# A change to a kernel

A Trainium2 kernel in raw Bass for eight cores. Each change is traced through the code before it is run; then its result is given, and at the end why.

## The inputs

From the reference program:

~~~python
kernel_name = 'mk_dlrm_tower_d1_rec_r8_3e640b'
~~~

The reference program's inputs, by name, type and shape, before any split over the cores:

~~~text
dense_ctx: float32 [2048, 16]
ids: int32 [2048, 32]
tbl_0: float32 [1250, 64]
tbl_1: float32 [1250, 64]
tbl_2: float32 [1000, 64]
tbl_3: float32 [12500, 64]
tbl_4: float32 [125000, 64]
tbl_5: float32 [1250, 64]
tbl_6: float32 [1000, 64]
tbl_7: float32 [1250, 64]
tbl_8: float32 [1250, 64]
tbl_9: float32 [125000, 64]
tbl_10: float32 [1000, 64]
tbl_11: float32 [12500, 64]
tbl_12: float32 [1000, 64]
tbl_13: float32 [1000, 64]
tbl_14: float32 [125000, 64]
tbl_15: float32 [1000, 64]
tbl_16: float32 [1000, 64]
tbl_17: float32 [12500, 64]
tbl_18: float32 [1250, 64]
tbl_19: float32 [1000, 64]
tbl_20: float32 [12500, 64]
tbl_21: float32 [1000, 64]
tbl_22: float32 [1250, 64]
tbl_23: float32 [1000, 64]
tbl_24: float32 [1000, 64]
tbl_25: float32 [1000, 64]
tbl_26: float32 [1250, 64]
tbl_27: float32 [1250, 64]
tbl_28: float32 [12500, 64]
tbl_29: float32 [12500, 64]
tbl_30: float32 [1000, 64]
tbl_31: float32 [1000, 64]
W_top1: float32 [512, 512]
b_top1: float32 [512]
W_top2: float32 [512, 256]
b_top2: float32 [256]
W_top3: float32 [256, 1]
L0_rec_kernel: float32 [64, 496, 64]
~~~

## The kernel

This version passes the check below. Lines that stand in the diff are not repeated here, as marked.

~~~python
from contextlib import ExitStack
import numpy as np
# ... lines 3 to 9 stand in the diff
ACT = mybir.ActivationFunctionType
CORES = 8
BATCH, FIELDS, DIM, DENSE = 2048, 32, 64, 16
H1, H2 = 512, 256
N = BATCH // CORES
# ... lines 15 to 34 stand in the diff
LOOKUP_PARTITIONS = LOOKUP_ROWS // LOOKUP_CHUNKS
ORDER = [f for f in range(FIELDS) if all(f not in pair for pair in LOOKUP_FIELDS.values())]
for phase, pair in LOOKUP_FIELDS.items():
    ORDER[2 * phase:2 * phase] = pair
# ... lines 39 to 130 stand in the diff
            return ctx.enter_context(nc.sbuf_tensor(name, shape, dt))
        def psum(name, shape):
# ... lines 133 to 165 stand in the diff
        e_ps = psum("e_ps", [128, 2, N])
        h1_ps = psum("h1_ps", [128, 2, N])
        ident_loaded = sem("ident_loaded")
        sel_loaded = sem("sel_loaded")
        idx_loaded = sem("idx_loaded")
# ... lines 171 to 191 stand in the diff
        pool_multiplied = sem("pool_multiplied")
        items_summed = sem("items_summed")
        z_stored = sem("z_stored")
        h1_formed = sem("h1_formed")
        h1_stored = sem("h1_stored")
        h2_formed = sem("h2_formed")
        h2_stored = sem("h2_stored")
# ... lines 199 to 206 stand in the diff
            return prod[:, i // 2 % (PROD_SLOTS // 2), :, i % 2, :]
# ... lines 208 to 322 stand in the diff
                pe.wait_ge(lookups_loaded[n], 2 * 16)
                for j in range(LOOKUP_CHUNKS):
                    pe.wait_ge(one_hot_ready, n * LOOKUP_CHUNKS + j + 1)
                    for field, here in enumerate(HALVES):
                        last = nc.tensor.matmul(e_out(p)[here], looked_in[:, n, field, j],
                                                one_hot[:, n, j, field],
# ... lines 329 to 389 stand in the diff
            def h1_step(n, b, starts):
                return nc.tensor.matmul(h1_out(n), w1_sb[:, b, n * 128:(n + 1) * 128], z_sb[:, b, :],
                                        start=starts and b == 0 and n % 2 == 0,
                                        stop=b == Z_BLOCKS - 1 and n % 2 == 1)
# ... lines 394 to 412 stand in the diff
                    for n in range(H1_BLOCKS):
                        last = h1_step(n, b, False)
# ... lines 415 to 538 stand in the diff
                     ).then_inc(h1_stored, 1)
            for j in range(H2_BLOCKS):
                act.wait_ge(h2_formed, j + 1)
                relu(h2_sb[:, j, :], t_ps[:, 0, 2 * j, :], b2_sb[:, j:j + 1]).then_inc(h2_stored, 1)
            act.wait_ge(y_formed, 1)
            nc.scalar.copy(y_sb[:], t_ps[0:1, 1, 0, :]).then_inc(y_stored, 1)
            act.wait_ge(y_stored, 1)
            act.dma_start(y_out, y_sb[:]).then_inc(y_written, 16)
            act.wait_ge(y_written, 16)
def kernel(**inputs):
    from concourse.bass_utils import run_bass_kernel_spmd
    nc = bass.Bass("TRN2", target_bir_lowering=False)
    repeated, per_core = {}, {}
    def declare(name, shape, dtype):
        return nc.dram_tensor(name, shape, mybir.dt.from_np(dtype), kind="ExternalInput").ap()
    def give(name, array):
        repeated[name] = np.ascontiguousarray(array)
        return declare(name, array.shape, array.dtype)
    def give_split(name, array):
        per_core[name] = np.ascontiguousarray(array)
        return declare(name, array.shape[1:], array.dtype)
    ordered = np.asarray(inputs["ids"])[:, ORDER]
    ids = ordered.reshape(CORES, SUBS, 128, FIELDS)
    ids = give_split("ids_in", ids.transpose(0, 2, 3, 1).reshape(CORES, 128, FIELDS * SUBS))
    wanted = ordered[:, [2 * p + field for p in LOOKUP_PHASES for field in range(2)]]
# ... lines 564 to 594 stand in the diff
~~~

## The check

Each version is built for the chip and then run in the instruction-level simulator with its race detector on. The run must end, and the outputs must be finite and agree with the reference within bounds. A version can fail by a data race, a semaphore race, a deadlock, NaN or inf, wrong values, a read of memory that it has not written, or a refusal by the build. The simulator fills memory that was never written with NaN and refuses most reads of bytes that still belong to an earlier tile. The race detector takes semaphore waits and drains, with what follows from them, as order. Queue order serves between TensorE's matmuls and transposes, except in the row-tile case below; on another engine it does not order a compute instruction's write after an earlier compute instruction's read, whatever the distance. It also counts as data races, when nothing orders them, two engines on one PSUM bank and 32-partition quadrant, reads included; two matmuls from different row tiles of one tiling mode into one bank and quadrant; and two Pool instructions in which different Q7 cores both read or both write the same 16 partitions, the cores being counted from each operand's start partition. A wait on an engine's compute instruction covers its earlier compute instructions. Most reads of SBUF or PSUM bytes last written under another tensor's name are refused, padding included.

## Change 1, to the kernel above

~~~diff
--- before.py
+++ after.py
@@ -3,7 +3,6 @@
 import concourse.bass as bass
 from concourse import mybir
 F32 = mybir.dt.float32
-F32R = mybir.dt.float32r
 I32 = mybir.dt.int32
 U32 = mybir.dt.uint32
 ALU = mybir.AluOpType
@@ -15,20 +14,11 @@
 SUBS = N // 128
 PAIRS = FIELDS * (FIELDS - 1) // 2
 PHASES = FIELDS // 2
-Z_ROWS_ALL = PAIRS + DENSE
-Z_BLOCKS = Z_ROWS_ALL // 128
+Z_BLOCKS = (PAIRS + DENSE) // 128
+Z_BANKS = Z_BLOCKS // 2
 H1_BLOCKS, H2_BLOCKS = H1 // 128, H2 // 128
-PIECE = 1024
-LOAD = 2 * PIECE
-K_COLS = PAIRS * DIM
-K_LOADS = -(-K_COLS // LOAD)
-LAST_WIDTH = (K_COLS - (K_LOADS - 1) * LOAD) // 2
-STAGE_SLOTS = 8
-MOVING_SLOTS = 4
 T_SLOTS = 2
 PROD_SLOTS = 8
-RAW_SLOTS, LO_SLOTS = 4, 3
-K_SLOTS = 8
 LOOKUP_FIELDS = {0: (2, 6), 2: (10, 12)}
 LOOKUP_PHASES = list(LOOKUP_FIELDS)
 LOOKUP_ROWS, LOOKUP_CHUNKS = 1000, 8
@@ -39,92 +29,66 @@
 def pair_row(r, c):
     r, c = sorted((ORDER[r], ORDER[c]))
     return r * (FIELDS - 1) - r * (r - 1) // 2 + c - r - 1
+def units_in_order():
+    units = []
+    for m in range(1, PHASES):
+        left = list(range(m))
+        if len(units) % 2:
+            units.append((m, left.pop(min(1, m - 1))))
+        if len(left) % 2:
+            left = left[1:] + left[:1] if left[0] == 0 else left
+        units += [(m, k) for k in left]
+    return units
+UNITS = units_in_order()
+TAILS = PHASES // 2
+K_COLS = len(UNITS) * 2 * DIM
+def unit_col(m, k):
+    return (m * (m - 1) // 2 + k) * 2 * DIM
+def tail_col(t):
+    return K_COLS + t * DIM
 def plan():
-    k_order, at = [], {}
-    for m in range(PHASES):
-        if m % 2:
-            for n in (m - 1, m):
-                at[(2 * n, 2 * n + 1)] = len(k_order) * DIM
-                k_order.append((2 * n, 2 * n + 1))
-        for k in ([m - 1] if m % 2 else []) + list(range(m - m % 2)):
-            for c in (2 * m, 2 * m + 1):
-                for r in (2 * k, 2 * k + 1):
-                    at[(r, c)] = len(k_order) * DIM
-                    k_order.append((r, c))
-    items = []
-    for m in range(PHASES):
-        if m % 2:
-            chunks = [(at[(2 * m - 2, c)], 2 * DIM, c) for c in (2 * m, 2 * m + 1)]
-            chunks += [(at[(2 * n, 2 * n + 1)], DIM, 2 * n + 1) for n in (m - 1, m)]
-            items.append({"m": m, "k": m - 1, "tail": m // 2, "chunks": chunks})
-        for k in range(0, m - 1, 2):
-            chunks = [(at[(2 * kk, c)], 2 * DIM, c) for kk in (k, k + 1) for c in (2 * m, 2 * m + 1)]
-            items.append({"m": m, "k": k, "tail": None, "chunks": chunks})
-    z_rows = [None] * Z_ROWS_ALL
-    per_bank = 2 * len(items) // Z_BLOCKS
-    for i, item in enumerate(items):
-        bank, s = divmod(i, per_bank)
-        for q, (_, columns, c) in enumerate(item["chunks"]):
-            row = 128 * (2 * bank + s % 2) + 32 * q + 2 * (s // 2)
-            if columns == DIM:
-                z_rows[row] = pair_row(c - 1, c)
-                z_rows[row + 1] = PAIRS + 2 * item["tail"] + q - 2
+    items = [(b[0], (a, b), None) for a, b in zip(UNITS[::2], UNITS[1::2])]
+    half = max(i for i, item in enumerate(items) if item[0] <= PHASES // 2 - 1) + 1
+    items.insert(half, (PHASES // 2 - 1, None, 0))
+    items.append((PHASES - 1, None, 1))
+    z_rows = [None] * (Z_BLOCKS * 128)
+    for i, (_, units, group) in enumerate(items):
+        bank, place = divmod(i // 2, 16)
+        for q in range(4):
+            row = 128 * (2 * bank + i % 2) + 32 * q + 2 * place
+            if units is None:
+                t = 4 * group + q
+                z_rows[row] = pair_row(4 * t, 4 * t + 1)
+                z_rows[row + 1] = pair_row(4 * t + 2, 4 * t + 3)
             else:
-                k = item["k"] + (q // 2 if item["tail"] is None else 0)
+                m, k = units[q % 2]
+                c = 2 * m + q // 2
                 z_rows[row] = pair_row(2 * k, c)
                 z_rows[row + 1] = pair_row(2 * k + 1, c)
-    assert sorted(z_rows) == list(range(Z_ROWS_ALL))
-    return k_order, items, z_rows
+    for j in range(2):
+        for q in range(4):
+            for e in range(2):
+                z_rows[128 * (2 + j) + 32 * q + 30 + e] = PAIRS + 8 * j + 2 * q + e
+    assert sorted(z_rows) == list(range(PAIRS + DENSE))
+    return items, z_rows
 HALVES = (slice(0, 64), slice(64, 128))
-K_ORDER, ITEM_LIST, Z_ROWS = plan()
+ITEM_LIST, Z_ROWS = plan()
 ITEMS = len(ITEM_LIST)
-Z_BANKS = Z_BLOCKS // 2
-ITEMS_PER_BANK = ITEMS // Z_BANKS
-LAST_ITEM = [max(i for i, x in enumerate(ITEM_LIST) if m in {c // 2 for _, _, c in x["chunks"]})
-             for m in range(PHASES)]
-LOADS_OF = [sorted({col // LOAD for col, _, _ in x["chunks"]}) for x in ITEM_LIST]
-LAST_ITEM_OF_LOAD = [max(i for i in range(ITEMS) if load in LOADS_OF[i]) for load in range(K_LOADS)]
-TENSOR_STEPS = """
-    T1 U2 T2 T3 F0 U4 T4 U4 T5 U2 F1 F2 U4 F3 T6 S0 F4 F5 S2 F6 T7 F7 S4 F8 F9 T8 S6 F10 F11 S8 F12
-    F13 T9 S10 F14 T10 F15 S12 F16 F17 S14 F18 F19 S16 T11 F20 T12 F21 S18 F22 F23 S20 F24 F25 S22
-    F26 F27 T13 T14 S24 F28 F29 S26 F30 F31 S28 F32 F33 S30 F34 F35 T15 S32 F36 F37 S34 F38 F39 S36
-    F40 F41 S38 F42 F43 H F44 F45 S40 F46 F47 S42 F48 F49 S44 F50 F51 S46 F52 F53 S48 F54 F55 S50
-    F56 F57 S52 F58 F59 S54 F60 F61 S56 F62 F63 S58 S60 S62
-"""
-VECTOR_STEPS = """
-    O4 O5 K0 E0 O6 O7 E1 K1 K2 M0 E2 E3 E4 M1 E5 M2 M3 E6 M4 K3 M5 M6 M7 E7 M8 M9 E8 M10 M11 K4 M12
-    K5 M13 M14 E9 M15 E10 M16 M17 K6 M18 M19 M20 M21 E11 M22 M23 K7 M25 E12 M26 M27 E13 M28 M29 M30
-    M31 E14 M33 M34 M35 E15 M36 M37 M38 M39 K11 M41 M42 M43 M44 M46 M47 M48 M49 M50 M51 M53 M54 M55
-    M56 M58 M59 M60 M61 M62 M63
-"""
-SCALAR_STEPS = """
-    K0 K1 E0 E1 L0 K2 L1 E2 E3 E4 L2 L3 E5 E6 K3 E7 K4 E8 K5 E9 E10 K6 E11 E12 K7 P24 K8 E13 K9 E14
-    P32 K10 Z0 E15 K11 P40 K12 P45 K13 K14 P52 K15 P57 Z1
-"""
-SYNC_STEPS = """
-    R2 P0 P1 P2 D4 R3 D5 R4 D6 P3 R5 D7 W D8 P4 P5 R6 D9 D10 P6 R7 D11 R8 P7 D12 R9 D13 P8 R10 P9
-    D14 R11 P10 D15 R12 P11 R13 P12 R14 P13 P14 R15 P15
-"""
-POOL_STEPS = """
-    M24 K8 K9 M32 K10 M40 K12 M45 K13 K14 M52 K15 M57
-"""
-POOL_ITEMS = [24, 32, 40, 45, 52, 57]
-EARLY = 4
-def vector_items(i):
+FIRST_ITEM = [min(i for i, x in enumerate(ITEM_LIST) if x[0] >= m) for m in range(PHASES)]
+POOL_ITEMS = [34, 38, 42, 46, 50, 54]
+H_AT = 50
+def transpose_before(item):
+    return [p for p in range(1, PHASES)
+            if max(0, FIRST_ITEM[p] - (0 if p < 5 else 1 if p < 7 else 3 if p < 11 else 6)) == item]
+def by_vector(i):
     return i + 1 - sum(j <= i for j in POOL_ITEMS)
-def wait_multiplied(engine, i, by_vector, by_pool):
+def wait_multiplied(engine, i, vector_sem, pool_sem):
     if i in POOL_ITEMS:
-        engine.wait_ge(by_pool, POOL_ITEMS.index(i) + 1)
+        engine.wait_ge(pool_sem, POOL_ITEMS.index(i) + 1)
     else:
-        engine.wait_ge(by_vector, vector_items(i))
-def uppers(p):
-    return 4 * min(p, EARLY) + 2 * max(0, p - EARLY)
-def placed_with(p):
-    return 2 * sum(x >= EARLY for x in range(p % MOVING_SLOTS, p + 1, MOVING_SLOTS))
-def steps(order):
-    return [(step[0], int(step[1:] or 0)) for step in order.split()]
-def dlrm_tower(nc, ids, lookup_ids, lookup_rows, tables, kernel, w1, b1, w2, b2, w3, dense, sel_in,
-               ident_in, y_out):
+        engine.wait_ge(vector_sem, by_vector(i))
+def dlrm_tower(nc, ids, lookup_ids, lookup_rows, tables, k_phases, k_tails, w1, b1, w2, b2, w3, dense,
+               sel_in, ident_in, y_out):
     ctx = ExitStack()
     with ctx:
         def sb(name, shape, dt=F32):
@@ -133,33 +97,29 @@
             return ctx.enter_context(nc.psum_tensor(name, shape, F32))
         def sem(name):
             return ctx.enter_context(nc.semaphore(name))
-        k_raw = sb("k_raw", [128, RAW_SLOTS, PIECE])
-        k_lo = sb("k_lo", [128, LO_SLOTS, PIECE], F32R)
-        k_split = sb("k_split", [128, K_SLOTS, LOAD], F32R)
+        k_sb = sb("k_sb", [128, K_COLS + TAILS * DIM])
         idx = sb("idx", [128, PHASES * 2 * SUBS], I32)
         wanted = sb("wanted", [LOOKUP_PARTITIONS, len(LOOKUP_PHASES), 2, N], I32)
         row_of = sb("row_of", [LOOKUP_PARTITIONS, LOOKUP_CHUNKS])
-        stage = sb("stage", [128, STAGE_SLOTS, SUBS, 2, DIM])
+        stage = sb("stage", [128, PHASES, SUBS, 2, DIM])
+        looked_in = sb("looked_in", [LOOKUP_PARTITIONS, len(LOOKUP_PHASES), 2, LOOKUP_CHUNKS, DIM])
         e_t = sb("e_t", [128, PHASES, N])
-        moving = sb("moving", [128, MOVING_SLOTS, 2, 2, N], F32R)
+        e_tail = sb("e_tail", [128, TAILS, N])
         prod = sb("prod", [128, PROD_SLOTS // 2, 4, 2, N])
         one_hot = prod[0:LOOKUP_PARTITIONS].rearrange("p a q j n -> p (a q j) n").rearrange(
             "p (l c f) n -> p l c f n", c=LOOKUP_CHUNKS, f=2)
         t_sb = sb("t_sb", [128, 4, N])
-        lone = sb("lone", [DIM + 1, PHASES, N])
         w1_sb = sb("w1_sb", [128, Z_BLOCKS, H1])
-        looked_in = w1_sb[0:LOOKUP_PARTITIONS].rearrange("p b (x d) -> p (b x) d", d=DIM).rearrange(
-            "p (l f c) d -> p l f c d", f=2, c=LOOKUP_CHUNKS)
         w2_sb = sb("w2_sb", [128, H1_BLOCKS, H2])
         w3_sb = sb("w3_sb", [128, H2_BLOCKS])
         b1_sb = sb("b1_sb", [128, H1_BLOCKS])
         b2_sb = sb("b2_sb", [128, H2_BLOCKS])
         z_sb = sb("z_sb", [128, Z_BLOCKS, N])
-        layers = stage.rearrange("p a s f d -> p (a s f d)").rearrange("p (b n) -> p b n", n=N)
-        h1_sb = layers[:, 0:H1_BLOCKS]
-        h2_sb = layers[:, H1_BLOCKS:H1_BLOCKS + H2_BLOCKS]
+        dense_sb = sb("dense_sb", [128, 2, N])
+        h1_sb = sb("h1_sb", [128, H1_BLOCKS, N])
+        h2_sb = sb("h2_sb", [128, H2_BLOCKS, N])
         y_sb = sb("y_sb", [1, N])
-        sel = sb("sel", [128, 94])
+        sel = sb("sel", [128, 62])
         ident = sb("ident", [128, 128])
         t_ps = psum("t_ps", [128, T_SLOTS, 4, N])
         z_ps = psum("z_ps", [128, Z_BANKS, 2, N])
@@ -171,21 +131,14 @@
         wanted_loaded = sem("wanted_loaded")
         lookups_loaded = [sem(f"lookups_loaded{p}") for p in LOOKUP_PHASES]
         one_hot_ready = sem("one_hot_ready")
+        k_loaded = [sem(f"k_loaded{m}") for m in range(PHASES)]
+        dense_zeroed = sem("dense_zeroed")
+        dense_loaded = sem("dense_loaded")
         mlp_weights_loaded = sem("mlp_weights_loaded")
-        raw_loaded = [sem(f"raw_loaded{s}") for s in range(RAW_SLOTS)]
-        hi_rounded = sem("hi_rounded")
-        hi_placed = sem("hi_placed")
-        lo_formed = [sem(f"lo_formed{s}") for s in range(LO_SLOTS)]
-        lo_placed = [sem(f"lo_placed{s}") for s in range(LO_SLOTS)]
-        gathered = [sem(f"gathered{s}") for s in range(STAGE_SLOTS)]
-        slots_granted = sem("slots_granted")
+        gathered = [sem(f"gathered{p}") for p in range(PHASES)]
         transposed = sem("transposed")
         e_t_ready = sem("e_t_ready")
-        e_upper_ready = sem("e_upper_ready")
-        e_lower_ready = sem("e_lower_ready")
-        e_copied = sem("e_copied")
-        e_placed = [sem(f"e_placed{s}") for s in range(MOVING_SLOTS)]
-        dense_loaded = sem("dense_loaded")
+        e_tail_ready = sem("e_tail_ready")
         items_formed = sem("items_formed")
         items_multiplied = sem("items_multiplied")
         items_copied = sem("items_copied")
@@ -199,8 +152,6 @@
         y_formed = sem("y_formed")
         y_stored = sem("y_stored")
         y_written = sem("y_written")
-        def width(load):
-            return PIECE if load < K_LOADS - 1 else LAST_WIDTH
         def e_out(p):
             return (e_ps, h1_ps)[p % 2][:, 0, :]
         def prod_slot(i):
@@ -208,115 +159,74 @@
         def by_pairs(chunks):
             return chunks.rearrange("p (a b) n -> p a b n", b=2)
         def rows_of(i):
-            k = ITEM_LIST[i]["k"]
-            return e_t[:, k:k + 2, :].unsqueeze(2).to_broadcast([128, 2, 2, N])
-        def wait_lower(engine, load):
-            engine.wait_ge(lo_formed[load % LO_SLOTS], load // LO_SLOTS + 1)
-        def split_k(engine, compute, load):
-            if load >= LO_SLOTS:
-                engine.wait_ge(lo_placed[load % LO_SLOTS], load // LO_SLOTS * 32)
-            engine.wait_ge(hi_rounded, load + 1)
-            compute.tensor_tensor(
-                k_lo[:, load % LO_SLOTS, 0:width(load)], k_raw[:, load % RAW_SLOTS, 0:width(load)],
-                k_split[:, load % K_SLOTS, 0:width(load)], ALU.subtract
-            ).then_inc(lo_formed[load % LO_SLOTS], 1)
+            _, units, group = ITEM_LIST[i]
+            if units is None:
+                return by_pairs(e_tail[:, 4 * group:4 * group + 4, :])
+            first, second = units[0][1], units[1][1]
+            return e_t[:, first:second + 1:second - first, :].unsqueeze(1).to_broadcast([128, 2, 2, N])
         block = ctx.enter_context(nc.Block())
         @block.gpsimd
         def _(pool):
+            nc.gpsimd.memset(dense_sb[:], 0.0).then_inc(dense_zeroed, 1)
             pool.wait_ge(idx_loaded, 16)
             for p in range(PHASES):
                 if p in LOOKUP_PHASES:
                     continue
-                if p >= STAGE_SLOTS:
-                    pool.wait_ge(transposed, p - STAGE_SLOTS + 1)
-                pool.sem_inc(slots_granted, 1)
                 for field in range(2):
                     for sub in range(SUBS):
                         column = (p * 2 + field) * SUBS + sub
                         pool.indirect_dma_start(
-                            stage[:, p % STAGE_SLOTS, sub, field, :], None,
-                            tables[2 * p + field],
+                            stage[:, p, sub, field, :], None, tables[2 * p + field],
                             bass.IndirectOffsetOnAxis(
                                 ap=idx[:, column:column + 1].bitcast(U32), axis=0),
-                        ).then_inc(gathered[p % STAGE_SLOTS], 16)
-            def multiply(i):
-                pool.wait_ge(items_summed, i - PROD_SLOTS + 1)
-                pool.wait_ge(items_copied, POOL_ITEMS.index(i) + 1)
+                        ).then_inc(gathered[p], 16)
+            for n, i in enumerate(POOL_ITEMS):
+                pool.wait_ge(items_summed, i // 2 * 2 - PROD_SLOTS + 2)
+                pool.wait_ge(items_copied, n + 1)
                 nc.gpsimd.tensor_tensor(
                     by_pairs(prod_slot(i)), by_pairs(t_sb[:]), rows_of(i), ALU.mult
                 ).then_inc(pool_multiplied, 1)
-            for step, n in steps(POOL_STEPS):
-                if step == "M":
-                    multiply(n)
-                else:
-                    split_k(pool, nc.gpsimd, n)
         @block.sync
         def _(sp):
-            def place_embeddings(p):
-                sp.wait_ge(e_lower_ready, 2 * (p + 1))
-                for field, here in enumerate(HALVES):
-                    parts = moving[:, p % MOVING_SLOTS, field].bitcast(F32)
-                    sp.dma_start(parts[HALVES[1 - field]], parts[here]
-                                 ).then_inc(e_placed[p % MOVING_SLOTS], 16)
-            def load_raw(load):
-                slot = load % RAW_SLOTS
-                if load > 1:
-                    sp.wait_ge(raw_loaded[(load - 1) % RAW_SLOTS], ((load - 1) // RAW_SLOTS + 1) * 16)
-                if load >= RAW_SLOTS:
-                    sp.wait_ge(hi_placed, load - RAW_SLOTS + 1)
-                    wait_lower(sp, load - RAW_SLOTS)
-                sp.dma_start(k_raw[:, slot, 0:width(load)], kernel[load, :, 0:width(load)]
-                             ).then_inc(raw_loaded[slot], 16)
-            def place_lower(load):
-                wait_lower(sp, load)
-                for piece in range(2):
-                    to = k_split[HALVES[1 - piece], load % K_SLOTS,
-                                 piece * width(load):(piece + 1) * width(load)]
-                    source = k_lo[HALVES[piece], load % LO_SLOTS, 0:width(load)]
-                    sp.dma_start(to.bitcast(F32), source.bitcast(F32)
-                                 ).then_inc(lo_placed[load % LO_SLOTS], 16)
             def load_tables(n):
                 for field in range(2):
                     sp.dma_start(looked_in[:, n, field], tables[2 * LOOKUP_PHASES[n] + field].rearrange(
                         "(p j) d -> p j d", j=LOOKUP_CHUNKS)).then_inc(lookups_loaded[n], 16)
-            def load_weights():
-                sp.wait_ge(transposed, LOOKUP_PHASES[-1] + 1)
-                for to, source in ((w1_sb, w1), (w2_sb, w2), (w3_sb, w3), (b1_sb, b1), (b2_sb, b2)):
-                    sp.dma_start(to[:], source).then_inc(mlp_weights_loaded, 16)
+            def load_k(m):
+                sp.dma_start(k_sb[:, unit_col(m, 0):unit_col(m, m)], k_phases[m]
+                             ).then_inc(k_loaded[m], 16)
             sp.dma_start(idx[:], ids).then_inc(idx_loaded, 16)
+            sp.dma_start(row_of[:], lookup_rows).then_inc(wanted_loaded, 16)
             sp.dma_start(wanted.rearrange("p l f n -> p (l f) n"), lookup_ids.unsqueeze(0).to_broadcast(
                 [LOOKUP_PARTITIONS, 2 * len(LOOKUP_PHASES), N])).then_inc(wanted_loaded, 16)
-            sp.dma_start(row_of[:], lookup_rows).then_inc(wanted_loaded, 16)
             load_tables(0)
-            load_raw(0)
-            load_raw(1)
             sp.dma_start(ident[:], ident_in).then_inc(ident_loaded, 16)
+            load_tables(1)
+            for m in range(1, 5):
+                load_k(m)
             sp.dma_start(sel[:], sel_in).then_inc(sel_loaded, 16)
-            sp.dma_start(lone[DIM:DIM + 1], dense).then_inc(dense_loaded, 16)
-            load_tables(1)
-            for step, n in steps(SYNC_STEPS):
-                if step == "R":
-                    load_raw(n)
-                elif step == "P":
-                    place_lower(n)
-                elif step == "D":
-                    place_embeddings(n)
-                else:
-                    load_weights()
+            sp.wait_ge(dense_zeroed, 1)
+            for q in range(4):
+                sp.dma_start(dense_sb[32 * q + 30:32 * q + 32], dense[q]).then_inc(dense_loaded, 16)
+            for m in range(5, 8):
+                load_k(m)
+            sp.dma_start(k_sb[:, K_COLS:], k_tails).then_inc(k_loaded[0], 16)
+            for m in range(8, PHASES):
+                load_k(m)
+            for to, source in ((w1_sb, w1), (w2_sb, w2), (w3_sb, w3), (b1_sb, b1), (b2_sb, b2)):
+                sp.dma_start(to[:], source).then_inc(mlp_weights_loaded, 16)
         @block.tensor
         def _(pe):
             def transpose_phase(p):
                 if p > 1:
-                    pe.wait_ge(e_upper_ready, uppers(p - 1))
+                    pe.wait_ge(e_tail_ready, p - 1)
                 if p in LOOKUP_PHASES:
                     look_up(p)
                     return
-                slot = p % STAGE_SLOTS
-                gathers = sum(x not in LOOKUP_PHASES for x in range(slot, p + 1, STAGE_SLOTS))
-                pe.wait_ge(gathered[slot], gathers * 2 * SUBS * 16)
+                pe.wait_ge(gathered[p], 2 * SUBS * 16)
                 for sub in range(SUBS):
                     last = nc.tensor.transpose(e_out(p)[:, sub * 128:(sub + 1) * 128],
-                                               stage[:, slot, sub].rearrange("p f d -> p (f d)"), ident[:])
+                                               stage[:, p, sub].rearrange("p f d -> p (f d)"), ident[:])
                 last.then_inc(transposed, 1)
             def look_up(p):
                 n = LOOKUP_PHASES.index(p)
@@ -329,61 +239,41 @@
                                                 start=j == 0, stop=j == LOOKUP_CHUNKS - 1)
                 last.then_inc(transposed, 1)
             def form(i):
-                item = ITEM_LIST[i]
-                for load in LOADS_OF[i]:
-                    pe.wait_ge(hi_placed, load + 1)
-                    pe.wait_ge(lo_placed[load % LO_SLOTS], (load // LO_SLOTS + 1) * 32)
-                m = item["m"]
-                if m < EARLY:
-                    pe.wait_ge(e_copied, m + 1)
-                else:
-                    pe.wait_ge(e_placed[m % MOVING_SLOTS], placed_with(m) * 16)
+                phase, units, group = ITEM_LIST[i]
+                slot = i % T_SLOTS
+                pe.wait_ge(e_t_ready, phase + 1)
                 if i >= T_SLOTS:
                     wait_multiplied(pe, i - T_SLOTS, items_multiplied, items_copied)
-                for q, (col, columns, c) in enumerate(item["chunks"]):
-                    load, at = divmod(col, LOAD)
-                    for part in range(2):
-                        last = nc.tensor.matmul(
-                            t_ps[0:columns, i % T_SLOTS, q, :],
-                            k_split[:, load % K_SLOTS, at:at + columns],
-                            moving[:, (c // 2) % MOVING_SLOTS, c % 2, part, :],
-                            start=(part == 0), stop=(part == 1))
+                if units is None:
+                    pe.wait_ge(k_loaded[0], 16)
+                    for q in range(4):
+                        t = 4 * group + q
+                        col = tail_col(t)
+                        for odd, here in enumerate(HALVES):
+                            rows, m = HALVES[1 - odd], 2 * t + odd
+                            last = nc.tensor.matmul(t_ps[here, slot, q, :], k_sb[rows, col:col + DIM],
+                                                    e_t[rows, m, :], start=q % 2 == 0, stop=q % 2 == 1)
+                else:
+                    for m in sorted({m for m, _ in units}):
+                        pe.wait_ge(k_loaded[m], 16)
+                    for b, (m, k) in enumerate(units):
+                        col = unit_col(m, k)
+                        for a, rows in enumerate(HALVES):
+                            last = nc.tensor.matmul(t_ps[:, slot, 2 * a + b, :],
+                                                    k_sb[rows, col:col + 2 * DIM], e_t[rows, m, :],
+                                                    start=b == 0, stop=b == 1)
                 last.then_inc(items_formed, 1)
             def sum_two(i):
                 if i == 0:
                     pe.wait_ge(sel_loaded, 16)
-                    pe.wait_ge(dense_loaded, 16)
-                bank, s = divmod(i, ITEMS_PER_BANK)
-                selector = slice(30 - s, 62 - s)
-                start, stop = s == 0, s == ITEMS_PER_BANK - 2
+                bank, place = divmod(i // 2, 16)
+                selector = sel[:, 30 - 2 * place:62 - 2 * place]
                 two = prod[:, i // 2 % (PROD_SLOTS // 2)]
-                if i == ITEMS - 2:
-                    for j in range(2):
-                        wait_multiplied(pe, i + j, items_multiplied, pool_multiplied)
-                        for q in range(4):
-                            last = nc.tensor.matmul(z_ps[32 * q:32 * q + 32, bank, j], sel[:, selector],
-                                                    two[:, q, j], start=False, stop=j == 1)
-                    last.then_inc(items_summed, 2)
-                    return
                 for j in range(2):
                     wait_multiplied(pe, i + j, items_multiplied, pool_multiplied)
-                tails = [ITEM_LIST[i + j]["tail"] for j in range(2)]
                 for q in range(4):
-                    if q < 2 or tails == [None, None]:
-                        last = nc.tensor.matmul(z_ps[32 * q:32 * q + 32, bank], sel[:, selector],
-                                                two[:, q], start=start, stop=stop)
-                        continue
-                    out = z_ps[32 * q:32 * q + 32, bank]
-                    if start:
-                        nc.tensor.matmul(out.rearrange("p j (a n) -> p (j a) n", n=128), sel[:, 62:94],
-                                         ident[:].unsqueeze(1).to_broadcast([128, 2 * SUBS, 128]),
-                                         start=True, stop=False)
-                    for j, tail in enumerate(tails):
-                        rows, source = 128, two[:, q, j, :]
-                        if tail is not None:
-                            rows, source = DIM + 1, lone[:, 2 * tail + q - 2, :]
-                        last = nc.tensor.matmul(out[:, j, :], sel[0:rows, selector], source,
-                                                start=False, stop=stop and j == 1)
+                    last = nc.tensor.matmul(z_ps[32 * q:32 * q + 32, bank], selector, two[:, q],
+                                            start=place == 0, stop=place == 15 or i == ITEMS - 2)
                 last.then_inc(items_summed, 2)
             def h1_out(n):
                 return (h1_ps, e_ps)[n // 2][:, n % 2, :]
@@ -394,19 +284,10 @@
             def h1_first_half():
                 pe.wait_ge(mlp_weights_loaded, 5 * 16)
                 pe.wait_ge(z_stored, 2)
-                pe.wait_ge(e_upper_ready, uppers(PHASES))
+                pe.wait_ge(e_tail_ready, PHASES)
                 for n in range(H1_BLOCKS):
                     for b in range(Z_BLOCKS // 2):
                         h1_step(n, b, True)
-            def h2_out(j):
-                return t_ps[:, 0, 2 * j, :]
-            def h2_step(b):
-                pe.wait_ge(h1_stored, b + 1)
-                for j in range(H2_BLOCKS):
-                    last = nc.tensor.matmul(h2_out(j), w2_sb[:, b, j * 128:(j + 1) * 128],
-                                            h1_sb[:, b, :], start=b == 0, stop=b == H1_BLOCKS - 1)
-                    if b == H1_BLOCKS - 1:
-                        last.then_inc(h2_formed, 1)
             def mlp_end():
                 for b in range(Z_BLOCKS // 2, Z_BLOCKS):
                     pe.wait_ge(z_stored, b + 1)
@@ -415,124 +296,84 @@
                         if b == Z_BLOCKS - 1 and n % 2:
                             last.then_inc(h1_formed, 2)
                 for b in range(H1_BLOCKS):
-                    h2_step(b)
+                    pe.wait_ge(h1_stored, b + 1)
+                    for j in range(H2_BLOCKS):
+                        last = nc.tensor.matmul(t_ps[:, 0, 2 * j, :], w2_sb[:, b, j * 128:(j + 1) * 128],
+                                                h1_sb[:, b, :], start=b == 0, stop=b == H1_BLOCKS - 1)
+                        if b == H1_BLOCKS - 1:
+                            last.then_inc(h2_formed, 1)
                 for j in range(H2_BLOCKS):
                     pe.wait_ge(h2_stored, j + 1)
                     last = nc.tensor.matmul(t_ps[0:1, 1, 0, :], w3_sb[:, j:j + 1], h2_sb[:, j, :],
                                             start=j == 0, stop=j == H2_BLOCKS - 1)
                 last.then_inc(y_formed, 1)
-            def keep_warm(matmuls):
-                for _ in range(matmuls):
-                    nc.tensor.matmul(z_ps[:, 1, 0, 0:128], ident[:], ident[:], start=True, stop=True)
             look_up(0)
             pe.wait_ge(ident_loaded, 16)
-            for step, n in steps(TENSOR_STEPS):
-                if step == "T":
-                    transpose_phase(n)
-                elif step == "F":
-                    form(n)
-                elif step == "S":
-                    sum_two(n)
-                elif step == "U":
-                    keep_warm(n)
-                else:
+            for i in range(ITEMS):
+                for p in transpose_before(i):
+                    transpose_phase(p)
+                if i == H_AT:
                     h1_first_half()
+                form(i)
+                if i % 2 and i > 1:
+                    sum_two(i - 3)
+            sum_two(ITEMS - 2)
             mlp_end()
         @block.vector
         def _(dve):
-            def e_lower(p):
-                for field, here in enumerate(HALVES):
-                    dve.wait_ge(e_upper_ready, uppers(p) + field + 1)
-                    parts = moving[here, p % MOVING_SLOTS, field]
-                    nc.vector.tensor_tensor(parts[:, 1, :], e_t[here, p, :], parts[:, 0, :],
-                                            ALU.subtract).then_inc(e_lower_ready, 1)
             def multiply(i):
-                item = ITEM_LIST[i]
-                k, slot, target = item["k"], i % T_SLOTS, prod_slot(i)
                 if i >= PROD_SLOTS:
-                    dve.wait_ge(items_summed, i - PROD_SLOTS + 1)
-                dve.wait_ge(e_t_ready, item["m"] + 1)
+                    dve.wait_ge(items_summed, i // 2 * 2 - PROD_SLOTS + 2)
+                if ITEM_LIST[i][1] is None:
+                    dve.wait_ge(e_tail_ready, ITEM_LIST[i][0] + 1)
+                else:
+                    dve.wait_ge(e_t_ready, ITEM_LIST[i][0] + 1)
                 dve.wait_ge(items_formed, i + 1)
-                if item["tail"] is None:
-                    nc.vector.tensor_tensor(
-                        by_pairs(target), by_pairs(t_ps[:, slot]), rows_of(i), ALU.mult
-                    ).then_inc(items_multiplied, 1)
-                else:
-                    nc.vector.tensor_tensor(
-                        target[:, 0:2, :], t_ps[:, slot, 0:2, :],
-                        e_t[:, k:k + 1, :].to_broadcast([128, 2, N]), ALU.mult)
-                    nc.vector.tensor_tensor(
-                        lone[0:DIM, k:k + 2, :], t_ps[0:DIM, slot, 2:4, :], e_t[0:DIM, k:k + 2, :],
-                        ALU.mult).then_inc(items_multiplied, 1)
-            def want(n):
-                n, part = divmod(n, LOOKUP_CHUNKS // 2)
-                for j in (2 * part, 2 * part + 1):
+                nc.vector.tensor_tensor(
+                    by_pairs(prod_slot(i)), by_pairs(t_ps[:, i % T_SLOTS]), rows_of(i), ALU.mult
+                ).then_inc(items_multiplied, 1)
+            dve.wait_ge(wanted_loaded, 2 * 16)
+            for n in range(len(LOOKUP_PHASES)):
+                for j in range(LOOKUP_CHUNKS):
                     for field in range(2):
                         last = nc.vector.tensor_scalar(one_hot[:, n, j, field], wanted[:, n, field],
                                                        row_of[:, j:j + 1], None, ALU.is_equal)
                     last.then_inc(one_hot_ready, 1)
-            dve.wait_ge(wanted_loaded, 2 * 16)
-            for part in range(LOOKUP_CHUNKS // 2):
-                want(part)
-            for step, n in steps(VECTOR_STEPS):
-                if step == "E":
-                    e_lower(n)
-                elif step == "K":
-                    split_k(dve, nc.vector, n)
-                elif step == "O":
-                    want(n)
-                else:
-                    multiply(n)
+            for i in range(ITEMS):
+                if i not in POOL_ITEMS:
+                    multiply(i)
+            dve.wait_ge(dense_loaded, 4 * 16)
+            dve.wait_ge(items_summed, ITEMS)
+            for j in range(2):
+                nc.vector.tensor_tensor(z_sb[:, 2 + j, :], z_ps[:, 1, j, :], dense_sb[:, j, :], ALU.add
+                                        ).then_inc(z_stored, 1)
         @block.scalar
         def _(act):
-            def split_k(load):
-                act.wait_ge(raw_loaded[load % RAW_SLOTS], (load // RAW_SLOTS + 1) * 16)
-                if load >= K_SLOTS:
-                    act.wait_ge(items_formed, LAST_ITEM_OF_LOAD[load - K_SLOTS] + 1)
-                raw, first, second = (k_raw[:, load % RAW_SLOTS, 0:width(load)], slice(0, width(load)),
-                                      slice(width(load), 2 * width(load)))
-                nc.scalar.copy(k_split[:, load % K_SLOTS, first], raw).then_inc(hi_rounded, 1)
-                nc.scalar.copy(k_split[HALVES[1], load % K_SLOTS, second], raw[HALVES[1]]
-                               ).then_inc(hi_placed, 1)
-            def e_upper(p):
+            def copy_phase(p):
                 act.wait_ge(transposed, p + 1)
                 nc.scalar.copy(e_t[:, p, :], e_out(p)).then_inc(e_t_ready, 1)
-                if p >= MOVING_SLOTS:
-                    act.wait_ge(items_formed, LAST_ITEM[p - MOVING_SLOTS] + 1)
-                for across in range(2 if p < EARLY else 1):
-                    for field, here in enumerate(HALVES):
-                        there = HALVES[field ^ across]
-                        nc.scalar.copy(moving[there, p % MOVING_SLOTS, field, 0, :], e_out(p)[here]
-                                       ).then_inc(e_upper_ready, 1)
-            def copy_lower(p):
-                for field, here in enumerate(HALVES):
-                    act.wait_ge(e_lower_ready, 2 * p + field + 1)
-                    last = nc.scalar.copy(moving[HALVES[1 - field], p % MOVING_SLOTS, field, 1, :],
-                                          moving[here, p % MOVING_SLOTS, field, 1, :])
-                last.then_inc(e_copied, 1)
+                here = HALVES[p % 2]
+                nc.scalar.copy(e_tail[here, p // 2, :], e_out(p)[here]).then_inc(e_tail_ready, 1)
             def copy_item(i):
                 n = POOL_ITEMS.index(i)
                 act.wait_ge(items_formed, i + 1)
                 if n > 0:
                     act.wait_ge(pool_multiplied, n)
                 nc.scalar.copy(t_sb[:], t_ps[:, i % T_SLOTS]).then_inc(items_copied, 1)
+            def store_first_bank():
+                act.wait_ge(items_summed, 32)
+                for j in range(2):
+                    nc.scalar.copy(z_sb[:, j, :], z_ps[:, 0, j]).then_inc(z_stored, 1)
             def relu(to, source, bias):
                 return nc.scalar.activation(to, source, ACT.Relu, bias=bias)
-            def store_z(bank):
-                act.wait_ge(items_summed, (bank + 1) * ITEMS_PER_BANK)
-                for j in range(2):
-                    nc.scalar.copy(z_sb[:, 2 * bank + j, :], z_ps[:, bank, j]).then_inc(z_stored, 1)
-            for step, n in steps(SCALAR_STEPS):
-                if step == "E":
-                    e_upper(n)
-                elif step == "L":
-                    copy_lower(n)
-                elif step == "K":
-                    split_k(n)
-                elif step == "P":
-                    copy_item(n)
-                else:
-                    store_z(n)
+            copy_phase(0)
+            for i in range(ITEMS):
+                for p in transpose_before(i):
+                    copy_phase(p)
+                if i in POOL_ITEMS:
+                    copy_item(i)
+                if i == 35:
+                    store_first_bank()
             for n in range(H1_BLOCKS):
                 act.wait_ge(h1_formed, n + 1)
                 relu(h1_sb[:, n, :], (h1_ps, e_ps)[n // 2][:, n % 2, :], b1_sb[:, n:n + 1]
@@ -564,31 +405,32 @@
     wanted = give_split("lookup_ids_in", wanted.reshape(CORES, N, -1).transpose(0, 2, 1))
     rows = np.arange(LOOKUP_ROWS, dtype=np.float32).reshape(LOOKUP_PARTITIONS, LOOKUP_CHUNKS)
     rows = give("lookup_rows_in", rows)
-    dense = np.asarray(inputs["dense_ctx"]).reshape(CORES, N, DENSE // 2, 2)
-    dense = give_split("dense_in", dense.transpose(0, 2, 3, 1).reshape(CORES, 1, DENSE, N))
+    dense = np.asarray(inputs["dense_ctx"]).reshape(CORES, N, 2, 4, 2)
+    dense = give_split("dense_in", dense.transpose(0, 3, 4, 2, 1))
     tables = [give(f"table_{f}", np.asarray(inputs[f"tbl_{f}"])) for f in ORDER]
     k = np.asarray(inputs["L0_rec_kernel"])
-    k = np.concatenate([k[:, pair_row(r, c), :] if ORDER[r] < ORDER[c] else k[:, pair_row(r, c), :].T
-                        for r, c in K_ORDER], axis=1)
-    loads = np.zeros((K_LOADS, 2, DIM, PIECE), k.dtype)
-    for load in range(K_LOADS):
-        width = PIECE if load < K_LOADS - 1 else LAST_WIDTH
-        for piece in range(2):
-            start = load * LOAD + piece * width
-            loads[load, piece, :, :width] = k[:, start:start + width]
-    k = give("kernel_in", loads.reshape(K_LOADS, 128, PIECE))
+    def weights(r, c):
+        pair = k[:, pair_row(r, c), :]
+        return pair if ORDER[r] < ORDER[c] else pair.T
+    k_phases = [None]
+    for m in range(1, PHASES):
+        halves = [np.concatenate([weights(r, c) for r in range(2 * m)], axis=1) for c in (2 * m, 2 * m + 1)]
+        k_phases.append(give(f"k{m}_in", np.concatenate(halves)))
+    k_tails = give("k_tails_in", np.concatenate(
+        [np.concatenate([weights(4 * t + 3, 4 * t + 2) for t in range(TAILS)], axis=1),
+         np.concatenate([weights(4 * t, 4 * t + 1) for t in range(TAILS)], axis=1)]))
     w1 = give("w1_in", np.asarray(inputs["W_top1"])[Z_ROWS].reshape(Z_BLOCKS, 128, H1).transpose(1, 0, 2))
     b1 = give("b1_in", np.asarray(inputs["b_top1"]).reshape(H1_BLOCKS, 128).T)
     w2 = give("w2_in", np.asarray(inputs["W_top2"]).reshape(H1_BLOCKS, 128, H2).transpose(1, 0, 2))
     b2 = give("b2_in", np.asarray(inputs["b_top2"]).reshape(H2_BLOCKS, 128).T)
     w3 = give("w3_in", np.asarray(inputs["W_top3"]).reshape(H2_BLOCKS, 128).T)
-    sel = np.zeros((128, 94), np.float32)
+    sel = np.zeros((128, 62), np.float32)
     sel[0:64, 30] = 1.0
     sel[64:128, 31] = 1.0
     sel = give("sel_in", sel)
     ident = give("ident_in", np.eye(128, dtype=np.float32))
     y = nc.dram_tensor("y_out", (1, N), F32, kind="ExternalOutput").ap()
-    dlrm_tower(nc, ids, wanted, rows, tables, k, w1, b1, w2, b2, w3, dense, sel, ident, y)
+    dlrm_tower(nc, ids, wanted, rows, tables, k_phases, k_tails, w1, b1, w2, b2, w3, dense, sel, ident, y)
     in_maps = [{**repeated, **{name: a[core] for name, a in per_core.items()}} for core in range(CORES)]
     result = run_bass_kernel_spmd(nc, in_maps, core_ids=list(range(CORES)))
     return np.concatenate([result.results[core]["y_out"].reshape(N, 1) for core in range(CORES)])
~~~

### Trace

1. Hunks in order.
   - Header: the F32R name goes. `Z_BANKS = 2`, and the slot constants for split kernels go.
   - `plan()` is rewritten: units of two phases, two tail items, new `z_rows`. Step lists become `FIRST_ITEM`, `transpose_before`, `POOL_ITEMS`, `H_AT`.
   - Buffers: resident `k_sb`, 16-phase `stage`, separate `looked_in`, `e_tail`, `dense_sb`, `h1_sb`, `h2_sb`; `sel` has 62 columns.
   - Semaphores: `k_loaded[m]`, one `gathered[p]` per phase, `dense_zeroed`, `e_tail_ready`.
   - Pool: memset, gathers without slot waits, six multiplies. SP: a straight load order.
   - PE: fp32 `form` on K=64 row halves, plain `sum_two`. DVE: multiplies, then the dense add for bank 1. ACT: `copy_phase`, `copy_item`, `store_first_bank`.
   - Host: `k_phases`, `k_tails`, dense layout.

2. Space, per partition: `k_sb` (15360+512)*4 = 63488, `stage` 16384, `looked_in` 8192, `e_t` 16384, `e_tail` 8192, `prod` 32768, `wanted`, `t_sb`, `w2_sb`, `z_sb`, `h1_sb` 4096 each, `w1_sb` 8192, `dense_sb` and `h2_sb` 2048 each. With the small ones the sum is about 180 KB, against the 208 KiB that the Trainium skill's SBUF page gives. PSUM: `t_ps` 4 banks, `z_ps` 2, `e_ps` 1, `h1_ps` 1, eight in all. Both fit.

3. Units by hand. m=1: (1,0). m=2: (2,1),(2,0). m=3: (3,1),(3,0),(3,2). m=4: k = 0..3. m=5: k = 1,2,3,4,0. m=6: k = 1,2,3,4,5,0. m=7: k = 1,0,2,3,4,5,6. The parity then repeats every four. Item 0 = (1,0),(2,1); item 2 = (3,0),(3,2); item 7 = (5,0),(6,1). Can `first:second+1:second-first` be empty or have step 0? Pairs are (0,1), (0,2) or (k,k+1), always ascending, so it always gives two entries. There are 120 units, hence 60 items, plus tails at 14 and 61: ITEMS = 62.

4. `z_rows`: items 0..31 fill places 0..15 of bank 0, items 32..61 places 0..14 of bank 1, and rows 32q+30+e of blocks 2 and 3 take the 16 dense rows. 480 + 16 pairs + 16 dense = 512; the assert holds. The selector slice at place 0 is 30:62 and at place 15 is 0:32, inside 62 columns; the ones land on columns 2*place and 2*place+1.

5. Values of a normal item. Output chunk is `2 * a + b`, with stationary rows `HALVES[a]`, which hold c = 2m+a. `z_rows` uses `units[q % 2]` and `c = 2 * m + q // 2`, the same mapping. `rows_of` broadcasts dim a and steps b over the two k. `k_phases` for m is 2m*64 = 128m columns, equal to `unit_col(m, m) - unit_col(m, 0)`.

6. Values of a tail item. For odd=0 the moving half is `e_t[64:128, 2t]` (field 4t+1), weights(4t, 4t+1) sit in rows 64:128, and output 0:64 meets `e_tail` half 0 from phase 2t, field 4t. For odd=1: moving field 4t+2, weights(4t+3, 4t+2) in rows 0:64, output 64:128 meets field 4t+3. Both match `pair_row(4t, 4t+1)` and `pair_row(4t+2, 4t+3)`.

7. Do row tiles meet in one bank and quadrant? In a normal item a=0 writes chunks 0,1 (first bank of the slot), a=1 chunks 2,3 (second bank). In a tail, row tile 64 writes partitions 0:64 and row tile 0 writes 64:128, so the quadrants differ. Between items of a slot, `wait_multiplied(pe, i - T_SLOTS, ...)` stands, even 12→14→16. Clean.

8. Written-bits. `start=b == 0` clears the bank, and b=1 without start overwrites cleared columns, as the Trainium skill's PSUM page describes for groups on disjoint columns. The tail does it with `q % 2 == 0` per half. `z_ps`: `start=place == 0` covers both j columns of each quadrant in one matmul; items 0 and 32 start their banks.

9. Transpose schedule. `FIRST_ITEM` for p=1..15 is 0,0,1,3,5,7,10,15,19,23,28,34,40,46,53. After offsets: 0,0,1,3,4,6,7,12,16,20,22,28,34,40,47. This is monotone and never after the first use. PE for p>1 waits `e_tail_ready` p-1, so phase p-2 has left its PSUM bank by both ACT copies. ACT uses the same list, so copies come in the order of the transposes.

10. `one_hot` lies over all of `prod`. Could item 0's product overwrite it early? Phases 1 and 2 are both transposed before item 0, so both look-ups precede `form(0)` on PE, and `dve.wait_ge(items_formed, i + 1)` covers them. The same wait orders the DVE rewrite after its own one-hot writes, through `one_hot_ready`.

11. Slot reuse in `prod`: item 8 waits `items_summed` 2, met by `sum_two(0)` at i=3; item 34 on Pool waits 28, met by `sum_two(26)` at i=29; item 60 waits 54, met at i=55. `sum_two(i-3)` needs only items i-3 and i-2. No cycle.

12. Pool items. `copy_item(34)` waits formed 35; `form(36)` waits `items_copied` 1; `sum_two(34)` after `form(37)` waits `pool_multiplied` 1. `copy_item(46)` waits `pool_multiplied` 3 (item 42), which needs `items_summed` 36, reached at i=37. Pool has no `e_t_ready` wait, but `items_copied` comes from ACT after the needed phase copies: item 34 reads phases 0 and 1, item 54 phases 0 and 2, all copied by i=0. `t_sb` rewriting waits for `pool_multiplied`.

13. ACT order around 35: `store_first_bank` waits `items_summed` 32, produced by `sum_two(30)` after `form(33)`, before anything ACT owes later. At 50 PE waits `z_stored` 2 and `e_tail_ready` 16; ACT supplied both by its i=47 step. `e_ps` and `h1_ps` are then free.

14. `z_stored` has two producers. Could DVE's increments meet the wait for 2? DVE waits `items_summed` 62, and PE reaches 62 only after that wait. Waits for 3 and 4 follow ACT's two for the same reason. No semaphore race.

15. Dense: Pool memset, `sp.wait_ge(dense_zeroed, 1)`, four DMAs, DVE waits 64. Host axes give (q, e, j, n), matching `dense_sb[32q+30+e, j, n]` and PAIRS+8j+2q+e. `z_ps` rows 30,31 in bank 1 get zeros from the selector. The add has one PSUM and one SBUF input, which is legal.

16. Loads: each `k_loaded[m]` has one DMA, with index 0 the tails; `gathered[p]` totals 64; weights 80. The 56 gathers are now issued without throttling. Whether descriptor space limits this, the Trainium skill gives no count; the printed code has no wait that could lock.

17. End: h2 writes `t_ps` slot 0, y slot 1; `sum_two(60)` already waited for items 60 and 61 to be multiplied. `h1_sb` and `h2_sb` are fresh buffers under their own names.

18. Weighing: no fault was found. The riskiest access is the product write over `one_hot`, closed by `dve.wait_ge(items_formed, i + 1)` with phase 2 looked up before item 0. Next is the shared `z_stored`, closed by PE's own wait at item 50. Residual doubt lies in the stepped slice and the unthrottled gathers. The forecast is a pass.

Verdict before the run: it passes the check (chance of passing: 88 in 100).

### Result

The version passed the check. It also gave the right result on a Trainium2 chip.

## Why change 1 passed

A near version deadlocked:

~~~text
DeadlockException: Deadlock detected!
simulate(): machine quiescent with 5 timeline(s) still parked — deadlock:
  Core 0: ACT waits for PE, PE waits for ACT.
  Core 0: ACT is stuck at I-1312 (EventSemaphore, just before kernel.py:354): transposed (Sem142) is 15 and must be >= 16. PE I-838 (Matmult, kernel.py:228) would add 1, but comes 32 instructions after I-806, where PE is stuck.
  Core 0: PE is stuck at I-806 (EventSemaphore, just before kernel.py:281): e_tail_ready (Sem144) is 15 and must be >= 16. ACT I-1314 (TensorCopy, kernel.py:356) would add 1, but comes 2 instructions after I-1312, where ACT is stuck.
[cut]
~~~

From that version to this one:

~~~diff
--- before.py
+++ after.py
@@ -77,8 +77,8 @@
 FIRST_ITEM = [min(i for i, x in enumerate(ITEM_LIST) if x[0] >= m) for m in range(PHASES)]
 POOL_ITEMS = [34, 38, 42, 46, 50, 54]
-H_AT = 48
+H_AT = 50
 def transpose_before(item):
     return [p for p in range(1, PHASES)
-            if max(0, FIRST_ITEM[p] - (0 if p < 5 else 1 if p < 7 else 3)) == item]
+            if max(0, FIRST_ITEM[p] - (0 if p < 5 else 1 if p < 7 else 3 if p < 11 else 6)) == item]
 def by_vector(i):
     return i + 1 - sum(j <= i for j in POOL_ITEMS)
~~~

The easiest place to break is the meeting of PE and ACT at `if i == H_AT: h1_first_half()`. That function reuses `e_ps` and `h1_ps`, so it waits `pe.wait_ge(e_tail_ready, PHASES)`, that is 16. The sixteenth increment comes from `copy_phase(15)`, which first needs `transposed` at 16, and PE adds that in program order through `transpose_before`.

`FIRST_ITEM[15]` is 53. Here the offset is 6, so phase 15 is transposed before item 47, ahead of `H_AT = 50`, and the wait can be met.

In the near version the offset was 3. Phase 15 came before item 50 while `H_AT = 48`. PE therefore stopped in `h1_first_half` with `e_tail_ready` at 15. ACT stopped with `transposed` at 15, and the transpose that would add one, I-838, lay 32 instructions behind PE's stuck I-806. The message names both sides of this cycle.

The deciding rule comes from the code and the message: an in-order engine cannot wait for a count that depends on its own later instruction. The other hand-offs hold too: `z_stored` 2 is supplied by `store_first_bank` at item 35, which needs only `sum_two(30)`, issued after `form(33)`.

The trace in hindsight. The forecast was right. Steps 9 and 13 decided it: phase 15 at item 47, `e_tail_ready` 16 before item 50. Recounted, the `FIRST_ITEM` list, its offsets, the 62 items, the `items_summed` thresholds and the SBUF sum hold. Step 16 left descriptor space for the 56 unthrottled gathers open; the simulator pass leaves that unproven for the chip, and the reported correct chip run settles it for this shape. The same runs settle the doubt about the stepped slice in `rows_of`.

To carry over. When a static schedule places a phase that reuses PSUM banks at a fixed item, compute the item of the last transpose and confirm that it precedes the phase's wait on the same engine's queue. Recheck whenever the fixed item or the prefetch offsets change.
